# A change to a kernel

A Trainium2 kernel in raw Bass. Each change is traced through the code before it is run; then its result is given, and at the end why.

## The inputs

The reference program's inputs, by name, type and shape:

~~~text
L0_attn_h: float32 [2, 2048, 256]
L0_attn_gamma: float32 [256]
L0_attn_beta: float32 [256]
L0_attn_Wq: float32 [256, 1024]
L0_attn_bq: float32 [1024]
L0_attn_Wk: float32 [256, 1024]
L0_attn_bk: float32 [1024]
L0_attn_Wv: float32 [256, 1024]
L0_attn_bv: float32 [1024]
L0_attn_Wo: float32 [1024, 256]
L0_attn_bo: float32 [256]
L0_ffn_w_gate: int32 [768, 256]
L0_ffn_w_up: int32 [768, 256]
L0_ffn_w_down: int32 [256, 768]
~~~

## The kernel

This version passes the check below. Parts that the changes do not touch are left out, as marked.

~~~python
from contextlib import ExitStack
import concourse.bass as bass
from concourse import mybir
ALU = mybir.AluOpType
ACT = mybir.ActivationFunctionType
AX = mybir.AxisListType
F32 = mybir.dt.float32
F32R = mybir.dt.float32r
BF16 = mybir.dt.bfloat16
I32 = mybir.dt.int32
P = 128
BATCH, SEQ, DM = 2, 2048, 256
HEADS, DK = 16, 64
HALF = DK // 2
HID = 768
PAIRS = HEADS // 2
TT = SEQ // P
KC = DM // P
MC = HID // P
QKV = 3 * P
TG = 4
GROUPS = TT // TG
NB = 512
BLOCKS = SEQ // NB
OC = HEADS * DK // P
# ... lines 26 to 28 left out
MASKED = -1e30
UNITS = [(b, j, max(0, j - 4 * b) * P) for b in range(BLOCKS) for j in range(4 * b + 4)]
# ... lines 31 to 48 stand in the diff
        def sb(name, shape, dt):
            return ctx.enter_context(nc.sbuf_tensor(name, shape, dt))
        def sem(name):
            return ctx.enter_context(nc.semaphore(name))
        cos_sb = sb("cos_sb", [P, SEQ], F32)
        sin_sb = sb("sin_sb", [P, SEQ], F32)
# ... lines 55 to 58 left out
        ones_f = sb("ones_f", [P, DK], F32)
# ... lines 60 to 63 left out
        b_qk = sb("b_qk", [P, 2, 2], F32)
# ... lines 65 to 76 left out
        ln_inv = sb("ln_inv", [P, TG], F32)
        pause = sb("pause", [P, 1], F32)
        with ExitStack() as ctx_attn:
            def sba(name, shape, dt):
                return ctx_attn.enter_context(nc.sbuf_tensor(name, shape, dt))
            hn = sba("hn", [P, 2, KC, SEQ], F32R)
# ... lines 83 to 90 stand in the diff
            v1 = sba("v1", [P, TT, P], F32)
            aux = sba("aux", [P, NB], F32R)
            o_sum = sba("o_sum", [P, NB], F32)
            r_t = sba("r_t", [P, NB], F32)
            r_b = sba("r_b", [P, NB], F32)
            o_n = sba("o_n", [P, NB], F32)
# ... lines 97 to 104 stand in the diff
        wo_raw = sb("wo_raw", [P, OC * DM], F32)
        silu_g = [wo_raw[:, 512 * i:512 * (i + 1)] for i in range(2)]
        hid_f = [wo_raw[:, 512 * i:512 * (i + 1)] for i in range(2, 4)]
        wo_raw = wo_raw[:, :]
        wo_hl = split_sb("wo_hl", OC * DM)
        wg_raw = sb("wg_raw", [P, KC * HID], I32)[:, :]
        wu_raw = sb("wu_raw", [P, KC * HID], I32)[:, :]
        wd_raw = sb("wd_raw", [P, MC * DM], I32)[:, :]
        wg_hl = split_sb("wg_hl", KC * HID)
        wu_hl = split_sb("wu_hl", KC * HID)
# ... lines 115 to 134 stand in the diff
        z_ps = ctx.enter_context(nc.psum_tensor("z_ps", [P, TG * DM], F32))[:, :]
        gu_bank = [gu_ps[:, i, :] for i in range(4)]
# ... lines 137 to 148 left out
        a_lo = sem("a_lo")
        w_in = sem("w_in")
        b_in = sem("b_in")
        w_hi = sem("w_hi")
# ... lines 153 to 160 stand in the diff
        qk_lo = sem("qk_lo")
        v_proj = sem("v_proj")
        v_done = sem("v_done")
        m_scored = sem("m_scored")
        maxed = sem("maxed")
# ... lines 166 to 168 left out
        aux_done = sem("aux_done")
        scored = sem("scored")
        exped = sem("exped")
        summed = sem("summed")
        pv_done = sem("pv_done")
        o_out = sem("o_out")
        r_done = sem("r_done")
        r_turned = sem("r_turned")
# ... lines 177 to 210 left out
        FIRST, MIDDLE, LAST = "first", "middle", "last"
# ... lines 212 to 217 left out
        def group_units(g):
            return range(GU * g, GU * g + GU)
# ... lines 220 to 224 left out
        def _(sp):
# ... lines 226 to 248 left out
            with sp.Fori(0, BATCH) as b:
                def load_ffn(dst, src, k, done):
                    sp.dma_start(dst.rearrange("p (k n) -> p k n", k=k),
                                 src.rearrange("(k p) n -> p k n", p=P)).then_inc(done, 16)
# ... lines 253 to 258 left out
                                 .rearrange("a (t p) d -> p (a t) d", p=P)).then_inc(hg_in, 16)
                def store_out(rows):
# ... lines 261 to 272 stand in the diff
                    sp.dma_start(attn[bass.ds(b, 1), bass.ds(head_rows, P), blk * NB:(blk + 1) * NB]
                                 .rearrange("a p n -> (a p) n"), o_n[:, :]).then_inc(o_stored, 16)
# ... lines 275 to 299 stand in the diff
                sp.wait_ge(w_lo, split)
# ... lines 301 to 307 stand in the diff
                sp.wait_ge(o_stored, all_stored)
                load_o(0)
                with sp.Fori(0, GROUPS - 1) as g:
                    c = b * GROUPS + g
                    split_o, added = sp.snap(c * OC + OC), sp.snap(c + 1)
                    next_rows = sp.snap(g * (TG * P) + TG * P)
# ... lines 314 to 322 left out
                with sp.Fori(0, GROUPS - 1) as g:
                    done, rows = sp.snap(b * GROUPS + g + 2), sp.snap(g * (TG * P))
                    sp.wait_ge(tile_done, done)
# ... lines 326 to 329 left out
            sp.wait_ge(w_in, 48 * (BATCH * PAIRS + 1))
            sp.wait_ge(b_in, 32 * (BATCH * PAIRS + 1))
            sp.wait_ge(out_stored, 16 * BATCH * GROUPS + 16)
        @block.gpsimd
        def _(pool):
            pool.wait_ge(primed, 1)
            with pool.Fori(0, BATCH) as b:
# ... lines 337 to 359 stand in the diff
        def _(act):
            act.wait_ge(const_in, 16 * 8)
# ... lines 362 to 366 left out
            with act.Fori(0, BATCH) as b:
                def weights(n):
                    act.wait_ge(w_in, n * 48 + 48)
                    if n is not pair_0:
# ... lines 371 to 388 stand in the diff
                def evict_o(n, blk):
                    act.wait_ge(pv_done, n * NG + (BLOCK_ENDS[blk] + 1))
                    act.wait_ge(normed, n * BLOCKS + (blk + 1))
# ... lines 392 to 401 stand in the diff
                      .then_inc(exped, 1)
                def attn_hi(c, k, first):
                    act.wait_ge(o_in, c * 16 + 16)
                    if not first:
                        act.wait_ge(y_done, c)
                    nc.scalar.activation(o_t[0][:, 512 * k:512 * (k + 1)], o_raw[:, k, :], ACT.Copy).then_inc(c_hi, 1)
                def split_ffn(n):
# ... lines 409 to 413 left out
                    nc.scalar.activation(dst[0], raw, ACT.Copy).then_inc(cw_hi, 1)
                def pair(kind, it, par, pr):
# ... lines 416 to 433 stand in the diff
                act.wait_ge(out_stored, b * (16 * GROUPS) + 16)
                weights(pair_0)
                def affine(i):
                    g, k = i // KC, i % KC
                    act.wait_ge(a_turned, b * 8 + (i + 1))
                    if i >= 2:
                        act.wait_ge(a_lo, b * 8 + (i - 1))
                    nc.scalar.activation(hn_f[i % 2], a_bank[i % 2], ACT.Identity,
                                         bias=bet[:, k:k + 1], scale=gam[:, k:k + 1]).then_inc(a_affine, 1)
                    act.wait_ge(a_affine, b * 8 + (i + 1))
                    nc.scalar.activation(hn[:, 0, k, 512 * g:512 * (g + 1)], hn_f[i % 2], ACT.Copy)\
# ... lines 445 to 462 stand in the diff
                def root(n):
                    act.wait_ge(ln_eps, n + 1)
                    nc.scalar.activation(ln_dev[:, :], ln_mv[:, :, 1], ACT.Sqrt).then_inc(ln_std, 1)
                def ffn_hi(c, turns):
                    act.wait_ge(ln_rows, c * TG + TG)
                    nc.scalar.activation(x1_keep, x1_g, ACT.Copy).then_inc(x_kept, 1)
                    for k in range(KC):
                        act.wait_ge(x_turned, c * KC + (k + 1))
# ... lines 471 to 506 left out
        def _(dve):
# ... lines 508 to 539 left out
            with dve.Fori(0, BATCH) as b:
                def weights(n):
                    dve.wait_ge(w_hi, n + 1)
                    nc.vector.tensor_tensor(w_hl[:, 1, :, :], w_raw[:, :, :, :].rearrange("p k j n -> p k (j n)"),
                                            w_hl[:, 0, :, :].bitcast(F32), ALU.subtract).then_inc(w_lo, 1)
                def maximum(n, m):
                    t, c, w = MUNITS[m]
                    dve.wait_ge(m_scored, n * NM + (m + 1))
                    parts = t // TG + 1
                    dst = mc[:, t // TG, t % TG, :] if parts == 1 else mpart[:, t % 2, :, c]
                    nc.vector.tensor_reduce(dst, m_ps[:, :, 0:w], AX.X, ALU.max, negate=True).then_inc(maxed, 1)
                    if parts > 1 and c == parts - 1:
                        dve.wait_ge(maxed, n * NM + (m + 1))
                        nc.vector.tensor_reduce(mc[:, t // TG, t % TG, :], mpart[:, t % 2, :, 0:parts],
                                                AX.X, ALU.min).then_inc(m_rows, 1)
                def spread(n, blk, first=False):
                    if blk == 0:
                        dve.wait_ge(maxed, n * NM + TG)
                    else:
                        dve.wait_ge(m_rows, n * (TT - TG) + TG * blk)
                    if not first:
# ... lines 561 to 563 left out
                def values(n, c, par, i):
# ... lines 565 to 590 stand in the diff
                    dve.wait_ge(r_inv, n * BLOCKS + (blk + 1))
                    nc.vector.transpose(r_b[:, :], r_i[:, :].unsqueeze(2).broadcast_to([P, NB // 32, 32])).then_inc(r_back, 1)
                def divide(n, blk):
# ... lines 594 to 596 left out
                    nc.vector.tensor_tensor(o_n[:, :], o_sum[:, :], r_b[:, :], ALU.mult).then_inc(normed, 1)
# ... lines 598 to 606 left out
                def pair(kind, it, par, pr):
# ... lines 608 to 630 stand in the diff
                dve.wait_ge(out_stored, b * (16 * GROUPS) + 16)
                weights(n)
                def rest(i):
                    g, k = i // KC, i % KC
                    dve.wait_ge(a_hi, b * 8 + (i + 1))
                    nc.vector.tensor_tensor(hn[:, 1, k, 512 * g:512 * (g + 1)], hn_f[i % 2],
                                            hn[:, 0, k, 512 * g:512 * (g + 1)].bitcast(F32), ALU.subtract)\
# ... lines 638 to 671 stand in the diff
                    for t in range(TG):
                        nc.vector.bn_stats(ln_stat[:, t, :], x[:, t * DM:(t + 1) * DM]).then_inc(ln_stats, 1)
# ... lines 674 to 678 left out
                    nc.vector.tensor_scalar(ln_mv[:, :, 1], ln_mv[:, :, 1], EPS, None, ALU.add).then_inc(ln_eps, 1)
# ... lines 680 to 682 left out
                    for t in range(TG):
                        nc.vector.tensor_scalar(x[:, t * DM:(t + 1) * DM], x[:, t * DM:(t + 1) * DM],
                                                ln_mv[:, t, 0:1], ln_inv[:, t:t + 1],
                                                ALU.subtract, ALU.mult).then_inc(rows_done, 1)
                def add_residual(c, first):
                    dve.wait_ge(hg_in, c * 16 + 16)
                    dve.wait_ge(y_done, c + 1)
                    if not first:
                        dve.wait_ge(x_kept, c)
                        dve.wait_ge(x_turned, c * KC)
# ... lines 693 to 765 left out
        def _(pe):
            def product(dst, lhs, rhs, first=True, last=True):
                nc.tensor.matmul(dst, lhs[0], rhs[0], start=first, stop=False)
                nc.tensor.matmul(dst, lhs[1], rhs[0], start=False, stop=False)
                return nc.tensor.matmul(dst, lhs[0], rhs[1], start=False, stop=last)
# ... lines 771 to 773 left out
            with pe.Fori(0, BATCH) as b:
                def turn_input(i):
                    g, k = i // KC, i % KC
# ... lines 777 to 780 left out
                    for j in range(TG):
# ... lines 782 to 796 stand in the diff
                        for k in range(KC):
                            last = product(v_bank[i][:, t * P:(t + 1) * P], [hn[:, x, k, here] for x in range(2)],
                                           [w_hl[:, x, k, 2 * P:3 * P] for x in range(2)],
                                           first=(k == 0), last=(k == KC - 1))
                    last.then_inc(v_proj, 1)
# ... lines 802 to 808 stand in the diff
                        last = nc.tensor.matmul(m_ps[:, a, 0:w], qk[par][rows, 0, q], qk[par][rows, 1, k],
                                                start=True, stop=not diag)
                    if diag:
                        for x in range(2):
                            for a, rows in enumerate(halves):
                                last = nc.tensor.matmul(m_ps[:, a, w - P + DK * x:w - P + DK * (x + 1)],
                                                        mask_b[rows, 2 + x, :], id_b[rows, :], start=False, stop=x == 1)
                    last.then_inc(m_scored, 1)
                def scores(kind, it, par, u):
                    blk, j, q0 = UNITS[u]
                    if kind is not FIRST or u >= 2:
# ... lines 820 to 826 stand in the diff
                    diag = j >= 4 * blk
                    for a, rows in enumerate(halves):
                        nc.tensor.matmul(dst[a], qk[par][rows, 1, k], qk[par][rows, 0, q], start=True, stop=False)
                    for a, rows in enumerate(halves):
                        nc.tensor.matmul(dst[a], qk[par][rows, 1, k], qk[par][rows, 2, q], start=False, stop=False)
                    for a, rows in enumerate(halves):
                        nc.tensor.matmul(dst[a], qk[par][rows, 3, k], qk[par][rows, 0, q], start=False, stop=False)
                    for a, rows in enumerate(halves):
                        last = nc.tensor.matmul(dst[a], ones_r[rows, :], aux[rows, q0:NB], start=False, stop=not diag)
                    if diag:
                        for x in range(2):
                            for a, rows in enumerate(halves):
                                last = nc.tensor.matmul(s_ps[:, two + a, q0 + DK * x:q0 + DK * (x + 1)],
                                                        mask_b[rows, x, :], id_b[rows, :], start=False, stop=x == 1)
                    last.then_inc(scored, 1)
                def turn_maxima(n, blk):
                    pe.wait_ge(mz_done, n * BLOCKS + (blk + 1))
                    for t in range(TG):
                        last = nc.tensor.transpose(x_ps[:, t * P:(t + 1) * P], mz[:, t, :], id_f[:, :])
                    last.then_inc(m_turned, 1)
                def weigh(kind, it, par, g):
                    for u in group_units(g):
                        blk, j, q0 = UNITS[u]
                        n = 4 * blk + 4
                        pe.wait_ge(exped, it * NU + (u + 1))
                        if j == 0:
                            pe.wait_ge(v_done, it * BLOCKS + (blk + 1))
                            if blk > 0 or kind is not FIRST:
                                pe.wait_ge(o_out, it * BLOCKS + blk)
                        for a, rows in enumerate(halves):
                            last = nc.tensor.matmul(o_ps[rows, q0:NB], v[par][:, j, rows], pt[:, u % SLOTS, a, q0:NB],
# ... lines 858 to 949 stand in the diff
                weigh(LAST, last_pair, 1, NG - 1)
                pe.wait_ge(r_turned, last_pair * BLOCKS + 3)
                sums(last_pair, BLOCKS - 1)
                def project_out(c, t0, t1):
                    for t in range(t0, t1):
                        for k in range(OC):
                            last = product(y_ps[:, t * DM:(t + 1) * DM],
                                           [x[:, 512 * k + t * P:512 * k + (t + 1) * P] for x in o_t],
                                           [x[:, k * DM:(k + 1) * DM] for x in wo_hl],
                                           first=(k == 0), last=(k == OC - 1))
                    if t1 == TG:
                        last.then_inc(y_done, 1)
                def turn_x1(c):
                    pe.wait_ge(ln_rows, c * TG + TG)
                    for k in range(KC):
# ... lines 965 to 967 left out
                        last.then_inc(x_turned, 1)
# ... lines 969 to 1047 left out
~~~

## The check

Each version is built for the chip and then run in the instruction-level simulator with its race detector on. The run must end, and the outputs must be finite and agree with the reference within bounds. A version can fail by a data race, a semaphore race, a deadlock, NaN or inf, wrong values, a read of memory that it has not written, or a refusal by the build. The simulator fills memory that was never written with NaN and refuses most reads of bytes that still belong to an earlier tile.

## Change 1, to the kernel above

~~~diff
--- before.py
+++ after.py
@@ -31,18 +31,21 @@
 NU = len(UNITS)
 MUNITS = [(t, c, min(NB, (t + 1) * P - c * NB)) for t in range(TT) for c in range(t // 4 + 1)]
 NM = len(MUNITS)
-GU = 4
+GU = 2
 NG = NU // GU
 AHEAD = 16
-SLOTS = 2 * GU
+SLOTS = 5
 def units_to(b):
     return sum(4 * a + 4 for a in range(b))
+XUSE = {0: "R3", 1: "M1", 2: "R0", 3: "Q0", 4: "K0", 5: "M2", 6: "R1", 7: "Q1", 8: "K1", 9: "V0", 10: "Q2", 11: "M3",
+        12: "R2", 13: "K2", 14: "V1", 15: "Q3", 16: "V2", 17: "K3", 18: "V3", 19: "M0"}
+SUMMED = {g: int(x[1]) for g, x in XUSE.items() if x[0] == "R"}
+TURN_M = {g: int(x[1]) for g, x in XUSE.items() if x[0] == "M"}
+PIECE = {g: (int(x[1]), "QK".index(x[0])) for g, x in XUSE.items() if x[0] in "QK"}
+VALUES = {g: int(x[1]) for g, x in XUSE.items() if x[0] == "V"}
+EVICTED = {(g + 1) % NG: blk for g, blk in SUMMED.items()}
 BLOCK_ENDS = [(units_to(b + 1) - 1) // GU for b in range(BLOCKS)]
-TURN_M = {0: 1, 2: 2, 5: 3, 9: 0}
-CHUNK = {2: 0, 4: 1, 6: 2, 8: 3}
-SUMMED = {1: 0, 3: 1, 6: 2, 0: 3}
-EVICTED = {2: 0, 4: 1, 7: 2, 1: 3}
-FFN_SPLIT = {5: 0, 6: 1, 7: 2, 8: 3}
+FFN_SPLIT = {9: 0, 11: 1, 13: 2, 15: 3}
 def postln_block_kernel(nc, h, gamma, beta, wqkv, bqk, bv, wo, bo, wgate_t, wup_t, wdown_t,
                         cos, sin, ident, masks, attn, out):
     with ExitStack() as ctx:
@@ -83,8 +86,9 @@
             qk0 = sba("qk0", [P, 4, SEQ], F32R)
             v0 = sba("v0", [P, TT, P], F32)
             w_hl = sba("w_hl", [P, 2, KC, QKV], F32R)
-            qr0 = sba("qr0", [P, 2, NB], F32)
-            rot0 = sba("rot0", [P, 2, NB], F32)
+            qr = sba("qr", [P, 2, NB], F32)
+            rot = sba("rot", [P, 2, NB], F32)
+            qc = sba("qc", [P, 2, 2, NB], F32)
             pt = sba("pt", [P, SLOTS, 2, NB], F32)
             acc = sba("acc", [P, 2, 2, NB], F32)
             qk1 = sba("qk1", [P, 4, SEQ], F32R)
@@ -97,8 +101,6 @@
         qk, v = [qk0, qk1], [v0, v1]
         h_all = pt[:, 0:4, :, :].rearrange("p s a n -> p (s a n)").rearrange("p (t d) -> p t d", t=TT)
         hn_f = [acc[:, i, 0, :] for i in range(2)]
-        qr = [qr0[:, :, :], pt[:, 4, :, :]]
-        rot = [rot0[:, :, :], pt[:, 5, :, :]]
         def split_sb(name, n):
             t = sb(name, [P, 2, n], F32R)
             return [t[:, 0, :], t[:, 1, :]]
@@ -115,20 +117,19 @@
         wd_hl = split_sb("wd_hl", MC * DM)
         h_g = sb("h_g", [P, TG * DM], F32)[:, :]
         x1_keep = sb("x1_keep", [P, TG * DM], F32)[:, :]
+        x1_g = sb("x1_g", [P, TG * DM], F32)[:, :]
+        out_g = sb("out_g", [P, TG * DM], F32)[:, :]
         o_raw = sb("o_raw", [P, OC, 512], F32)
         o_t = split_sb("o_t", OC * 512)
         x1_t = split_sb("x1_t", KC * 512)
         hid_t = split_sb("hid_t", MC * 512)
-        x1_g = sb("x1_g", [P, TG * DM], F32)[:, :]
-        out_g = sb("out_g", [P, TG * DM], F32)[:, :]
         with ExitStack() as ctx_ps:
             s_ps = ctx_ps.enter_context(nc.psum_tensor("s_ps", [P, 4, NB], F32))
             m_ps = ctx_ps.enter_context(nc.psum_tensor("m_ps", [P, 2, NB], F32))
             o_ps = ctx_ps.enter_context(nc.psum_tensor("o_ps", [P, NB], F32))
             x_ps = ctx_ps.enter_context(nc.psum_tensor("x_ps", [P, NB], F32))
-        q_bank = [m_ps[:, 0, :], s_ps[:, 0, :]]
-        k_bank = [m_ps[:, 1, :], s_ps[:, 1, :]]
-        v_bank = [x_ps[:, :], s_ps[:, 2, :]]
+        qk_bank = [[m_ps[:, 0, :], m_ps[:, 1, :]], [s_ps[:, 0, :], s_ps[:, 1, :]], [x_ps[:, :], x_ps[:, :]]]
+        v_bank = [x_ps[:, :], s_ps[:, 2, :], x_ps[:, :]]
         a_bank = [s_ps[:, 3, :], o_ps[:, :]]
         gu_ps = ctx.enter_context(nc.psum_tensor("gu_ps", [P, 4, 512], F32))
         y_ps = ctx.enter_context(nc.psum_tensor("y_ps", [P, TG * DM], F32))[:, :]
@@ -153,8 +154,8 @@
         w_lo = sem("w_lo")
         qk_proj = sem("qk_proj")
         qk_raw = sem("qk_raw")
-        rot_in = sem("rot_in")
-        rot_first = [sem(f"rot_first{i}") for i in range(2)]
+        rot_in = [[sem(f"rot_in{a}{i}") for i in range(2)] for a in range(2)]
+        cos_done = sem("cos_done")
         rope_mul = sem("rope_mul")
         roped = sem("roped")
         qk_hi = sem("qk_hi")
@@ -261,12 +262,12 @@
                     sp.dma_start(out[bass.ds(b, 1), bass.ds(rows, TG * P), :]
                                  .rearrange("a (t p) d -> p (a t) d", p=P),
                                  out_g.rearrange("p (t d) -> p t d", t=TG)).then_inc(out_stored, 16)
-                def swap_halves(n, c, i, swapped):
-                    done = sp.snap((n * BLOCKS + c) * 2 + 2)
+                def swap_halves(n, c, a):
+                    done = sp.snap((n * BLOCKS + c) * 2 + (a + 1))
                     sp.wait_ge(qk_raw, done)
                     for p in range(0, P, HALF):
                         q = p + HALF if p % DK == 0 else p - HALF
-                        sp.dma_start(rot[i][p:p + HALF, :, :], qr[i][q:q + HALF, :, :]).then_inc(swapped, 16)
+                        sp.dma_start(rot[p:p + HALF, a, :], qr[q:q + HALF, a, :]).then_inc(rot_in[a][c % 2], 16)
                 def store_attn(it, head_rows, blk):
                     done = sp.snap(it * BLOCKS + (blk + 2))
                     sp.wait_ge(normed, done)
@@ -275,25 +276,26 @@
                 def pair(kind, it, par, pr):
                     rows = sp.snap(pr * P)
                     for g in range(NG):
-                        if g == 0 and kind is not LAST:
+                        if g == 2 and kind is not LAST:
                             split, coming, cols = sp.snap(it + 2), sp.snap(pr + 2), sp.snap(pr * P + 2 * P)
                             sp.wait_ge(w_lo, split)
                             load_w(cols)
                             load_b(coming, cols, par)
+                        if g in PIECE and kind is not LAST:
+                            swap_halves(it + 1, *PIECE[g])
                         if g == 1 and kind is not FIRST:
                             store_attn(it - 1, sp.snap(pr * P - P), BLOCKS - 1)
                         if g == 1 and kind is LAST:
                             turned, split = sp.snap(it * NG), sp.snap(it * BLOCKS + BLOCKS)
+                            halves_split = sp.snap(it * (2 * BLOCKS) + 2 * BLOCKS)
                             sp.wait_ge(pv_done, turned)
-                            sp.wait_ge(qk_lo, split)
+                            sp.wait_ge(qk_lo, halves_split)
                             sp.wait_ge(v_done, split)
                             load_ffn(wo_raw, wo, OC, wo_in)
                             load_ffn(wg_raw, wgate_t, KC, cw_in)
                             load_ffn(wu_raw, wup_t, KC, cw_in)
                             load_ffn(wd_raw, wdown_t, MC, cw_in)
                             load_h(0)
-                        if g in CHUNK and kind is not LAST:
-                            swap_halves(it + 1, CHUNK[g], 0, rot_in)
                         if g in EVICTED and g != 1:
                             store_attn(it, rows, EVICTED[g])
                 split = sp.snap(b * PAIRS + 1)
@@ -301,7 +303,8 @@
                 load_w(P)
                 load_b(1, P, 1)
                 for c in range(BLOCKS):
-                    swap_halves(b * PAIRS, c, c % 2, rot_first[c % 2])
+                    for a in range(2):
+                        swap_halves(b * PAIRS, c, a)
                 each_pair(sp, pair, b)
                 store_attn(b * PAIRS + (PAIRS - 1), (PAIRS - 1) * P, BLOCKS - 1)
                 all_stored = sp.snap(b * (16 * BLOCKS * PAIRS) + (16 * BLOCKS * PAIRS + 16))
@@ -337,23 +340,23 @@
                 def pair(kind, it, par, pr):
                     for u in range(NU):
                         blk, j, q0 = UNITS[u]
-                        sums = acc[:, blk % 2, :, q0:NB]
-                        probs = pt[:, u % SLOTS, :, q0:NB]
                         if j == 0 and blk > 0:
                             continue
                         pool.wait_ge(exped, it * NU + (u + 1))
                         if j <= 1 and (kind is not FIRST or blk >= 2):
                             pool.wait_ge(r_done, it * BLOCKS + (blk - 1))
-                        if j == 0:
-                            nc.gpsimd.tensor_tensor(acc[:, 0, :, 0:P], probs[:, :, 0:P],
-                                                    ones_f[:, 0:1].unsqueeze(1).broadcast_to([P, 2, P]), ALU.mult)\
-                              .then_inc(summed, 1)
-                        elif j == 1:
-                            nc.gpsimd.tensor_tensor(sums, pt[:, (u - 1) % SLOTS, :, q0:NB], probs, ALU.add)\
-                              .then_inc(summed, 2 if blk > 0 else 1)
-                        else:
-                            pool.wait_ge(summed, it * NU + u)
-                            nc.gpsimd.tensor_tensor(sums, sums, probs, ALU.add).then_inc(summed, 1)
+                        for a in range(2):
+                            sums = acc[:, blk % 2, a, q0:NB]
+                            probs = pt[:, u % SLOTS, a, q0:NB]
+                            if j == 0:
+                                nc.gpsimd.tensor_tensor(acc[:, 0, a, 0:P], probs[:, 0:P],
+                                                        ones_f[:, 0:1].broadcast_to([P, P]), ALU.mult).then_inc(summed, 1)
+                            elif j == 1:
+                                nc.gpsimd.tensor_tensor(sums, pt[:, (u - 1) % SLOTS, a, q0:NB], probs, ALU.add)\
+                                  .then_inc(summed, 3 if blk > 0 and a == 1 else 1)
+                            else:
+                                pool.wait_ge(summed, it * (2 * NU) + (2 * u + a - 1))
+                                nc.gpsimd.tensor_tensor(sums, sums, probs, ALU.add).then_inc(summed, 1)
                 pool.wait_ge(out_stored, b * (16 * GROUPS) + 16)
                 each_pair(pool, pair, b)
         @block.scalar
@@ -371,18 +374,18 @@
                         act.wait_ge(v_proj, n * BLOCKS)
                     nc.scalar.activation(w_hl[:, 0, :, :], w_raw[:, :, :, :].rearrange("p k j n -> p k (j n)"), ACT.Copy)\
                       .then_inc(w_hi, 1)
-                def chunk_raw(n, c, par, i, free=True):
-                    if c == 0:
+                def piece_raw(n, c, a, par, i, first=False):
+                    if c == 0 and a == 0:
                         act.wait_ge(b_in, n * 32 + 32)
-                    if free:
-                        act.wait_ge(qk_lo, n * BLOCKS + (c if i == 0 and free is True else c - 1))
-                    for a, bank in ((0, q_bank[i]), (1, k_bank[i])):
-                        act.wait_ge(qk_proj, (n * BLOCKS + c) * 2 + (a + 1))
-                        nc.scalar.activation(qr[i][:, a, :], bank, ACT.Identity, bias=b_qk[:, par, a:a + 1])\
-                          .then_inc(qk_raw, 1)
-                def chunk_hi(n, c, par, i):
-                    act.wait_ge(roped, n * BLOCKS + (c + 1))
-                    nc.scalar.activation(qk[par][:, 0:2, NB * c:NB * (c + 1)], qr[i], ACT.Copy).then_inc(qk_hi, 1)
+                    if not first:
+                        act.wait_ge(roped, n * (2 * BLOCKS) + (2 * c + a - 1))
+                    act.wait_ge(qk_proj, n * (2 * BLOCKS) + (2 * c + a + 1))
+                    nc.scalar.activation(qr[:, a, :], qk_bank[i][a], ACT.Identity, bias=b_qk[:, par, a:a + 1])\
+                      .then_inc(qk_raw, 1)
+                def piece_hi(n, c, a, par):
+                    act.wait_ge(roped, n * (2 * BLOCKS) + (2 * c + a + 1))
+                    nc.scalar.activation(qk[par][:, a, NB * c:NB * (c + 1)], qc[:, c % 2, a, :], ACT.Copy)\
+                      .then_inc(qk_hi, 1)
                 def shifts(n, blk):
                     act.wait_ge(m_turned, n * BLOCKS + (blk + 1))
                     nc.scalar.activation(aux[:, :], x_ps[:, :], ACT.Copy).then_inc(aux_done, 1)
@@ -392,10 +395,9 @@
                     nc.scalar.activation(o_sum[:, :], o_ps[:, :], ACT.Copy).then_inc(o_out, 1)
                 def exp_unit(kind, it, u):
                     blk, j, q0 = UNITS[u]
-                    if u % GU == 0 and (kind is not FIRST or u >= SLOTS):
-                        act.wait_ge(pv_done, it * NG + (u // GU - 1))
                     if kind is not FIRST or u >= SLOTS:
-                        act.wait_ge(summed, it * NU + (u - SLOTS + 1))
+                        act.wait_ge(pv_done, it * NG + ((u - SLOTS) // GU + 1))
+                        act.wait_ge(summed, it * (2 * NU) + 2 * (u - SLOTS + 1))
                     act.wait_ge(scored, it * NU + (u + 1))
                     two = 2 * (u % 2)
                     nc.scalar.activation(pt[:, u % SLOTS, :, q0:NB], s_ps[:, two:two + 2, q0:NB], ACT.Exp, scale=SCALE)\
@@ -416,18 +418,16 @@
                     for g in range(NG):
                         if g in EVICTED and (g != 1 or kind is not FIRST):
                             evict_o(it - 1 if g == 1 else it, EVICTED[g])
-                        if kind is FIRST and g == 1:
-                            act.wait_ge(qk_lo, it * BLOCKS + BLOCKS)
+                        if g - 2 in PIECE and kind is not LAST:
+                            piece_hi(it + 1, *PIECE[g - 2], 1 - par)
                         for u in group_units(g):
                             exp_unit(kind, it, u)
-                        if g - 1 in CHUNK and kind is not LAST:
-                            chunk_hi(it + 1, CHUNK[g - 1], 1 - par, 0)
                         if g == 0 and kind is not LAST:
                             weights(it + 1)
                         if g in TURN_M and (g != NG - 1 or kind is not LAST):
                             shifts(it + 1 if g == NG - 1 else it, TURN_M[g])
-                        if g in CHUNK and kind is not LAST:
-                            chunk_raw(it + 1, CHUNK[g], 1 - par, 0)
+                        if g in PIECE and kind is not LAST:
+                            piece_raw(it + 1, *PIECE[g], 1 - par, 2)
                         if g in FFN_SPLIT and kind is LAST:
                             split_ffn(FFN_SPLIT[g])
                 pair_0 = b * PAIRS
@@ -445,18 +445,25 @@
                       .then_inc(a_hi, 1)
                 for i in range(4):
                     affine(i)
-                chunk_raw(pair_0, 0, 0, 0, free=None)
+                for a in range(2):
+                    piece_raw(pair_0, 0, a, 0, 0, first=True)
                 affine(4)
                 affine(5)
-                chunk_raw(pair_0, 1, 0, 1, free=None)
+                for a in range(2):
+                    piece_raw(pair_0, 1, a, 0, 1)
                 affine(6)
                 affine(7)
-                chunk_hi(pair_0, 0, 0, 0)
-                chunk_raw(pair_0, 2, 0, 0, free="even")
-                chunk_hi(pair_0, 1, 0, 1)
-                chunk_raw(pair_0, 3, 0, 1)
-                chunk_hi(pair_0, 2, 0, 0)
-                chunk_hi(pair_0, 3, 0, 1)
+                for a in range(2):
+                    piece_hi(pair_0, 0, a, 0)
+                for a in range(2):
+                    piece_raw(pair_0, 2, a, 0, 0)
+                for a in range(2):
+                    piece_hi(pair_0, 1, a, 0)
+                for a in range(2):
+                    piece_raw(pair_0, 3, a, 0, 1)
+                for c in (2, 3):
+                    for a in range(2):
+                        piece_hi(pair_0, c, a, 0)
                 shifts(pair_0, 0)
                 each_pair(act, pair, b)
                 evict_o(b * PAIRS + (PAIRS - 1), BLOCKS - 1)
@@ -565,26 +572,35 @@
                     dve.wait_ge(v_proj, n * BLOCKS + (c + 1))
                     if c == 0:
                         dve.wait_ge(b_in, n * 32 + 32)
+                    if c == 0 and i == 2:
+                        dve.wait_ge(pv_done, n * NG - NG)
                     nc.vector.tensor_tensor(v[par][:, TG * c:TG * (c + 1), :],
                                             v_bank[i].rearrange("p (t n) -> p t n", t=TG),
                                             b_v[:, par, :].unsqueeze(1).broadcast_to([P, TG, P]), ALU.add)\
                       .then_inc(v_done, 1)
-                def rope(n, c, i):
+                def cosine(n, c, a, par, i):
+                    if c >= 2 or i == 2:
+                        dve.wait_ge(qk_lo, n * (2 * BLOCKS) + (2 * c + a - 3))
+                    dve.wait_ge(qk_raw, n * (2 * BLOCKS) + (2 * c + a + 1))
+                    nc.vector.scalar_tensor_tensor(qc[:, c % 2, a, :], qk_bank[i][a], b_qk[:, par, a:a + 1],
+                                                   cos_sb[:, NB * c:NB * (c + 1)], ALU.add, ALU.mult).then_inc(cos_done, 1)
+                def sine(n, c, a):
+                    i = 2 * c + a
+                    dve.wait_ge(rot_in[a][c % 2], n * (BLOCKS * 32) + 64 * (c // 2 + 1))
+                    nc.vector.tensor_tensor(rot[:, a, :], rot[:, a, :], sin_sb[:, NB * c:NB * (c + 1)], ALU.mult)\
+                      .then_inc(rope_mul, 1)
+                    dve.wait_ge(rope_mul, n * (2 * BLOCKS) + (i + 1))
+                    dve.wait_ge(cos_done, n * (2 * BLOCKS) + (i + 1))
+                    nc.vector.tensor_tensor(qc[:, c % 2, a, :], qc[:, c % 2, a, :], rot[:, a, :], ALU.add).then_inc(roped, 1)
+                def piece_lo(n, c, a, par):
                     here = slice(NB * c, NB * (c + 1))
-                    nc.vector.tensor_tensor(rot[i], rot[i], sin_sb[:, here].unsqueeze(1).broadcast_to([P, 2, NB]),
-                                            ALU.mult).then_inc(rope_mul, 1)
-                    nc.vector.tensor_tensor(qr[i], qr[i], cos_sb[:, here].unsqueeze(1).broadcast_to([P, 2, NB]),
-                                            ALU.mult).then_inc(rope_mul, 1)
-                    dve.wait_ge(rope_mul, (n * BLOCKS + c) * 2 + 2)
-                    nc.vector.tensor_tensor(qr[i], qr[i], rot[i], ALU.add).then_inc(roped, 1)
-                def chunk_lo(n, c, par, i):
-                    here = slice(NB * c, NB * (c + 1))
-                    dve.wait_ge(qk_hi, n * BLOCKS + (c + 1))
-                    nc.vector.tensor_tensor(qk[par][:, 2:4, here], qr[i], qk[par][:, 0:2, here].bitcast(F32),
+                    dve.wait_ge(qk_hi, n * (2 * BLOCKS) + (2 * c + a + 1))
+                    nc.vector.tensor_tensor(qk[par][:, 2 + a, here], qc[:, c % 2, a, :], qk[par][:, a, here].bitcast(F32),
                                             ALU.subtract).then_inc(qk_lo, 1)
-                def invert(n, blk):
+                def turn_sums(n, blk):
                     dve.wait_ge(r_done, n * BLOCKS + (blk + 1))
                     nc.vector.transpose(r_t[:, :], x_ps[:, :]).then_inc(r_turned, 1)
+                def invert(n, blk):
                     dve.wait_ge(r_turned, n * BLOCKS + (blk + 1))
                     nc.vector.reciprocal(r_i[:, :], r_t[:, :].rearrange("p (c i) -> p c i", i=32)[:, :, 0])\
                       .then_inc(r_inv, 1)
@@ -608,23 +624,24 @@
                     for g in range(NG):
                         ended = EVICTED.get(g) if g != 1 or kind is not FIRST else None
                         if ended is not None:
-                            invert(it - 1 if g == 1 else it, ended)
+                            turn_sums(it - 1 if g == 1 else it, ended)
+                        if g - 1 in PIECE and kind is not LAST:
+                            cosine(it + 1, *PIECE[g - 1], 1 - par, 2)
+                        if g - 1 in VALUES and kind is not LAST:
+                            values(it + 1, VALUES[g - 1], 1 - par, 2)
                         for m in group_maxima(kind, g):
                             maximum(it, m) if m < NM else maximum(it + 1, m - NM)
                         if g in TURN_M and (g != NG - 1 or kind is not LAST):
                             spread(it + 1 if g == NG - 1 else it, TURN_M[g])
+                        if g == 1 and kind is not LAST:
+                            weights(it + 1)
+                        if g - 1 in PIECE and kind is not LAST:
+                            sine(it + 1, *PIECE[g - 1])
                         if ended is not None:
+                            invert(it - 1 if g == 1 else it, ended)
                             divide(it - 1 if g == 1 else it, ended)
-                        if g - 1 in CHUNK and kind is not LAST:
-                            chunk_lo(it + 1, CHUNK[g - 1], 1 - par, 0)
-                        if g == 0 and kind is not LAST:
-                            weights(it + 1)
-                        if g in CHUNK and kind is not LAST:
-                            if g == 2 and kind is not FIRST:
-                                dve.wait_ge(pv_done, it * NG)
-                            values(it + 1, CHUNK[g], 1 - par, 0)
-                            dve.wait_ge(rot_in, ((b * (PAIRS - 1) + pr) * BLOCKS + (CHUNK[g] + 1)) * 64)
-                            rope(it + 1, CHUNK[g], 0)
+                        if g - 2 in PIECE and kind is not LAST:
+                            piece_lo(it + 1, *PIECE[g - 2], 1 - par)
                         if g in FFN_SPLIT and kind is LAST:
                             split_ffn(FFN_SPLIT[g])
                 n = b * PAIRS
@@ -638,34 +655,41 @@
                       .then_inc(a_lo, 1)
                 for i in range(4):
                     rest(i)
-                values(n, 0, 0, 0)
+                def unturned(c):
+                    for a in range(2):
+                        cosine(n, c, a, 0, c % 2)
+                    values(n, c, 0, c % 2)
+                def turned(c):
+                    for a in range(2):
+                        sine(n, c, a)
+                def remainders(c):
+                    for a in range(2):
+                        piece_lo(n, c, a, 0)
+                unturned(0)
+                turned(0)
                 rest(4)
                 rest(5)
-                dve.wait_ge(rot_first[0], b * 128 + 64)
-                rope(n, 0, 0)
-                values(n, 1, 0, 1)
+                unturned(1)
+                turned(1)
                 rest(6)
                 rest(7)
-                chunk_lo(n, 0, 0, 0)
-                dve.wait_ge(rot_first[1], b * 128 + 64)
-                rope(n, 1, 1)
+                remainders(0)
+                unturned(2)
                 for m in range(TG):
                     maximum(n, m)
-                values(n, 2, 0, 0)
-                chunk_lo(n, 1, 0, 1)
-                dve.wait_ge(rot_first[0], b * 128 + 128)
-                rope(n, 2, 0)
+                turned(2)
+                remainders(1)
+                unturned(3)
                 for m in range(TG, 3 * TG):
                     maximum(n, m)
-                values(n, 3, 0, 1)
-                chunk_lo(n, 2, 0, 0)
-                dve.wait_ge(rot_first[1], b * 128 + 128)
-                rope(n, 3, 1)
+                turned(3)
+                remainders(2)
                 for m in range(3 * TG, AHEAD):
                     maximum(n, m)
                 spread(n, 0, first=True)
-                chunk_lo(n, 3, 0, 1)
+                remainders(3)
                 each_pair(dve, pair, b)
+                turn_sums(b * PAIRS + (PAIRS - 1), BLOCKS - 1)
                 invert(b * PAIRS + (PAIRS - 1), BLOCKS - 1)
                 divide(b * PAIRS + (PAIRS - 1), BLOCKS - 1)
                 def norm(x, n, rows_done):
@@ -782,15 +806,14 @@
                         last = nc.tensor.transpose(a_bank[i % 2][:, j * P:(j + 1) * P],
                                                    h_all[:, TG * g + j, k * P:(k + 1) * P], id_f[:, :])
                     last.then_inc(a_turned, 1)
-                def project_qk(n, c, i):
+                def project(n, c, a, i):
                     here = slice(NB * c, NB * (c + 1))
-                    if c == 0:
+                    if c == 0 and a == 0:
                         pe.wait_ge(w_lo, n + 1)
-                    for a, bank in ((0, q_bank[i]), (1, k_bank[i])):
-                        for k in range(KC):
-                            last = product(bank, [w_hl[:, x, k, a * P:(a + 1) * P] for x in range(2)],
-                                           [hn[:, x, k, here] for x in range(2)], first=(k == 0), last=(k == KC - 1))
-                        last.then_inc(qk_proj, 1)
+                    for k in range(KC):
+                        last = product(qk_bank[i][a], [w_hl[:, x, k, a * P:(a + 1) * P] for x in range(2)],
+                                       [hn[:, x, k, here] for x in range(2)], first=(k == 0), last=(k == KC - 1))
+                    last.then_inc(qk_proj, 1)
                 def project_v(n, c, i):
                     for t in range(TG):
                         here = slice(NB * c + P * t, NB * c + P * (t + 1))
@@ -802,7 +825,7 @@
                 def maxima(n, par, m):
                     t, c, w = MUNITS[m]
                     if c == 0 and t % TG == 0:
-                        pe.wait_ge(qk_hi, n * BLOCKS + (t // TG + 1))
+                        pe.wait_ge(qk_hi, n * (2 * BLOCKS) + 2 * (t // TG + 1))
                     diag = c == t // TG
                     q, k = slice(t * P, (t + 1) * P), slice(NB * c, NB * c + w)
                     for a, rows in enumerate(halves):
@@ -820,7 +843,7 @@
                         pe.wait_ge(exped, it * NU + (u - 1))
                     if j == 0:
                         pe.wait_ge(aux_done, it * BLOCKS + (blk + 1))
-                        pe.wait_ge(qk_lo, it * BLOCKS + (blk + 1))
+                        pe.wait_ge(qk_lo, it * (2 * BLOCKS) + 2 * (blk + 1))
                     q, k = slice(NB * blk + q0, NB * (blk + 1)), slice(j * P, (j + 1) * P)
                     two = 2 * (u % 2)
                     dst = [s_ps[:, two + a, q0:NB] for a in range(2)]
@@ -858,92 +881,88 @@
                                                     start=(j == 0), stop=(j == n - 1), skip_group_check=True)
                     last.then_inc(pv_done, 1)
                 def sums(it, blk):
-                    pe.wait_ge(summed, it * NU + units_to(blk + 1))
+                    pe.wait_ge(summed, it * (2 * NU) + 2 * units_to(blk + 1))
                     for a, rows in enumerate(halves):
                         last = nc.tensor.matmul(x_ps[rows, :], ones_f[:, :], acc[:, blk % 2, a, :], start=True, stop=True)
                     last.then_inc(r_done, 1)
                 def pair(kind, it, par, pr):
                     nxt = kind is not LAST
+                    def shared_free(g):
+                        for before in range(g - 1, -2, -1):
+                            x = XUSE[before % NG]
+                            n, i = (it if before >= 0 else it - 1), int(x[1])
+                            if x[0] in "QKV" and nxt:
+                                if x[0] == "V":
+                                    pe.wait_ge(v_done, n * BLOCKS + (BLOCKS + i + 1))
+                                else:
+                                    pe.wait_ge(cos_done, n * (2 * BLOCKS) + (2 * BLOCKS + 2 * i + "QK".index(x[0]) + 1))
+                                return
+                            if x[0] == "M":
+                                own = n if before % NG < NG - 1 else n + 1
+                                pe.wait_ge(aux_done, own * BLOCKS + (i + 1))
+                                return
+                            if x[0] == "R" and (before > 0 or kind is not FIRST):
+                                own = n if before > 0 else n - 1
+                                pe.wait_ge(r_turned, own * BLOCKS + (i + 1))
+                                return
                     for g in range(NG):
                         ms = group_maxima(kind, g)
-                        for i, u in enumerate(group_units(g)):
-                            scores(kind, it, par, u)
-                            for m in ms[i:i + 1]:
-                                pe.wait_ge(maxed, it * NM + m)
-                                if i == 0 and g - 1 in CHUNK and nxt:
-                                    pe.wait_ge(qk_raw, (it * BLOCKS + (BLOCKS + CHUNK[g - 1])) * 2 + 2)
-                                maxima(it, par, m) if m < NM else maxima(it + 1, 1 - par, m - NM)
+                        us = group_units(g)
+                        for i in range(GU):
+                            if i == 0 and len(ms) > 0:
+                                pe.wait_ge(maxed, it * NM + ms[0])
+                                maxima(it, par, ms[0]) if ms[0] < NM else maxima(it + 1, 1 - par, ms[0] - NM)
+                            scores(kind, it, par, us[i])
+                        if len(ms) > 0:
+                            pe.wait_ge(maxed, it * NM + ms[1])
+                            maxima(it, par, ms[1]) if ms[1] < NM else maxima(it + 1, 1 - par, ms[1] - NM)
                         if g in TURN_M and (g != NG - 1 or nxt):
-                            if g == 2:
-                                pe.wait_ge(r_turned, it * BLOCKS + 1)
-                            elif g == 5 and nxt:
-                                pe.wait_ge(v_done, it * BLOCKS + (BLOCKS + 2))
-                            elif g == 5:
-                                pe.wait_ge(r_turned, it * BLOCKS + 2)
-                            elif g == 9:
-                                pe.wait_ge(v_done, it * BLOCKS + (BLOCKS + 4))
+                            shared_free(g)
                             turn_maxima(it + 1 if g == NG - 1 else it, TURN_M[g])
-                        if g in CHUNK and nxt:
-                            c = CHUNK[g]
-                            pe.wait_ge(maxed, it * NM + (ms[-1] + 1))
-                            project_qk(it + 1, c, 0)
-                            if c == 0 or c == 2:
-                                pe.wait_ge(aux_done, it * BLOCKS + (3 if c == 0 else 4))
-                            else:
-                                pe.wait_ge(r_turned, it * BLOCKS + (2 if c == 1 else 3))
-                            project_v(it + 1, c, 0)
+                        if g in PIECE and nxt:
+                            shared_free(g)
+                            project(it + 1, *PIECE[g], 2)
+                        if g in VALUES and nxt:
+                            shared_free(g)
+                            project_v(it + 1, VALUES[g], 2)
                         if g > 0:
                             weigh(kind, it, par, g - 1)
                         elif kind is not FIRST:
                             weigh(kind, it - 1, 1 - par, NG - 1)
                         if g in SUMMED and (g > 0 or kind is not FIRST):
-                            blk = SUMMED[g]
-                            if blk == 3:
-                                pe.wait_ge(aux_done, it * BLOCKS + 2)
-                            elif blk == 0 and kind is not FIRST:
-                                pe.wait_ge(r_turned, it * BLOCKS)
-                            elif blk == 0:
-                                pe.wait_ge(aux_done, it * BLOCKS + 2)
-                            elif nxt:
-                                pe.wait_ge(v_done, it * BLOCKS + (BLOCKS + (1 if blk == 1 else 3)))
-                            else:
-                                pe.wait_ge(aux_done, it * BLOCKS + (3 if blk == 1 else 4))
-                            sums(it - 1 if g == 0 else it, blk)
+                            shared_free(g)
+                            sums(it - 1 if g == 0 else it, SUMMED[g])
                 pe.wait_ge(out_stored, b * (16 * GROUPS) + 16)
                 n = b * PAIRS
                 for i in range(4):
                     turn_input(i)
-                pe.wait_ge(a_lo, b * 8 + 2)
-                project_qk(n, 0, 0)
-                project_v(n, 0, 0)
+                def project_chunk(c):
+                    pe.wait_ge(a_lo, b * 8 + 2 * (c + 1))
+                    if c >= 2:
+                        pe.wait_ge(cos_done, n * (2 * BLOCKS) + 2 * (c - 1))
+                        pe.wait_ge(v_done, n * BLOCKS + (c - 1))
+                    for a in range(2):
+                        project(n, c, a, c % 2)
+                    project_v(n, c, c % 2)
+                project_chunk(0)
                 turn_input(4)
                 turn_input(5)
-                pe.wait_ge(a_lo, b * 8 + 4)
-                project_qk(n, 1, 1)
-                project_v(n, 1, 1)
+                project_chunk(1)
                 turn_input(6)
                 turn_input(7)
-                pe.wait_ge(a_lo, b * 8 + 6)
-                pe.wait_ge(qk_raw, n * (2 * BLOCKS) + 2)
-                pe.wait_ge(v_done, n * BLOCKS + 1)
-                project_qk(n, 2, 0)
-                project_v(n, 2, 0)
-                pe.wait_ge(qk_raw, n * (2 * BLOCKS) + 6)
+                project_chunk(2)
+                pe.wait_ge(cos_done, n * (2 * BLOCKS) + 6)
                 for m in range(TG):
                     if m > 0:
                         pe.wait_ge(maxed, n * NM + m)
                     maxima(n, 0, m)
-                pe.wait_ge(a_lo, b * 8 + 8)
-                pe.wait_ge(qk_raw, n * (2 * BLOCKS) + 4)
-                pe.wait_ge(v_done, n * BLOCKS + 2)
-                project_qk(n, 3, 1)
-                project_v(n, 3, 1)
+                project_chunk(3)
                 for m in range(TG, AHEAD):
                     pe.wait_ge(maxed, n * NM + m)
                     maxima(n, 0, m)
                 pe.wait_ge(v_done, n * BLOCKS + 3)
                 turn_maxima(n, 0)
-                pe.wait_ge(qk_raw, n * (2 * BLOCKS) + 8)
+                pe.wait_ge(cos_done, n * (2 * BLOCKS) + 8)
                 pe.wait_ge(v_done, n * BLOCKS + 4)
                 each_pair(pe, pair, b)
                 last_pair = b * PAIRS + (PAIRS - 1)
~~~

### Trace

1. Hunks in diff order.
- Constants: GU 4 to 2, SLOTS 8 to 5, and the XUSE tables that schedule one user of `x_ps` per group. NU is 4+8+12+16 = 40, so NG = 20.
- SBUF: one `qr`, one `rot`, new `qc`, a shorter `pt`; `x1_g`/`out_g` move ahead of `o_raw`.
- Banks: `qk_bank`, `v_bank` gain index 2, both `x_ps`.
- Semaphores: four `rot_in`, new `cos_done`.
- SP: swaps per (chunk, a); load_w at g 2; FFN load waits.
- Pool: each sum split by head a; `summed` counts 80 per pair.
- ACT: `piece_raw`, `piece_hi`, new slot waits in `exp_unit`.
- DVE: `cosine`, `sine`, `piece_lo`, `turn_sums`, reordered pair and prologue.
- PE: `project`, `shared_free`, reordered group body and prologue.

2. Space and aliasing. From the attention base, hn ends at 32768, qk0 65536, v0 73728, w_hl 79872, qr 83968, rot 88064, qc 96256, pt 116736. In the FFN map, wd_hl ends at 79872, h_g 83968, x1_keep 88064, x1_g 92160, out_g 96256, o_raw 112640. So h_g lies on qr, and o_raw lies exactly on `h_all` (slots 0 to 3 of pt). Attention shrinks by 4096 bytes. Is the early h_g load safe? It follows `sp.wait_ge(qk_lo, halves_split)` with it*8+8, after every use of qr by that pair's pieces. `wo_raw` to `wd_raw` end at 43008, inside hn and qk0, which the LAST pair (par 1) does not use. The next batch's writes to qc follow `out_stored`. That place is sound.

3. qr and rot reuse. `piece_raw` waits roped >= 8n+2c+a-1, which is piece index 2c+a-2, the previous user of qr[:, a]. That piece's `sine` had waited for all four swap DMAs (64), so the DMA has finished reading. `rot_in[a][c % 2]` receives 128 per pair, and the wait 128n+64(c//2+1) is the full count. A second swap on that semaphore starts only after `qk_raw` of a later piece, which is after the first was consumed. No two swaps mix their increments.

4. qc. `cosine` waits qk_lo >= 8n+2c+a-3, index 2c+a-4, the same half two chunks back. For c=0, a=0 in a pair it is 8n-3: index 5 of the pair before, Q2 or K2 as it should be. The piece order by group is Q0 3, K0 4, Q1 7, K1 8, Q2 10, K2 13, Q3 15, K3 17, which agrees with the counts. The operand `qk_bank[i][a]` is the only PSUM input, as the Trainium skill's PSUM page demands of a VectorE instruction; the others are SBUF at partition 0. Legal.

5. ACT and DVE on bank x_ps. `piece_raw` reads it, then `cosine` waits `qk_raw` for that piece, so the reads do not meet. PE's next use goes through `shared_free`: at g=4 it finds Q0 at 3 and waits cos_done; at g=3 it finds R0 and waits r_turned; at g=10 it finds V0 and waits v_done. In the prologue chunk 2 waits cos_done 8n+2 and v_done 4n+1. Bank ownership closes.

6. Do the waits form a cycle? At g=4, PE's K0 needs cosine Q0 at DVE g=4, which needs ACT's piece_raw at g=3 and PE's Q0 at g=3. SP stores block 0 at g=3 before swapping K0; DVE's divide at g=3 comes before its sine at g=4. At g=13 SP swaps K2 before its store, and DVE's sine for it is at 14. SP's load at g=2 needs w_lo from DVE g=1. In the prologue piece_raw chunk 1 needs `turned(0)`, which DVE reaches before `rest(4)`. No cycle appears. `group_maxima` is left out.

7. `summed` arithmetic. Block 0: u=0 gives 1+1, u=1 gives 1+1. A later block: j=0 gives nothing, j=1 gives 1+3. Total 80. An add at j>=2 waits 2u+a-1: at u=2, a=0 it waits 3, met by (1, a=0); a=1 waits 4, met by (1, a=1). For u=6 (block 1, j=2) the waits 11 and 12 are met when (5, a=1) brings the count from 9 to 12. The accumulation chain is right.

8. Slot reuse by `exp_unit`. The PE side: unit 5 waits pv_done it*20+1, group 0, which read slots 0 and 1. Unit 0 of a later pair waits it*20-2, whose last group is 17, holding unit 35 in slot 0. Unit 3 waits it*20, group 19, unit 38 in slot 3. These are right. The Pool side is `summed >= it*80 + 2*(u-SLOTS+1)`. For unit 6 that is 4, so slot 1's reader is done. For unit 9 (slot 4, unit 4, j=0 of block 1) it is 10, reached only when unit 5's a=1 adds 3 and lands on 12, so the pair read of slots 4 and 0 is covered. For unit 5 it is 2.

9. Who reads slot 0 in block 0? Unit 0 copies `probs[:, 0:P]`, giving 2 increments. Unit 1 then reads it again: `nc.gpsimd.tensor_tensor(sums, pt[:, (u - 1) % SLOTS, a, q0:NB], probs, ALU.add)` with u=1 and q0=128, that is slot 0, columns 128 to 511, both heads. Those two instructions bring summed to 3 and 4. Unit 5 is (blk 1, j 1, q0 0) and writes all 512 columns of slot 0, `pt[:, u % SLOTS, :, q0:NB]`, after only 2. The write may thus start while Pool has yet to read slot 0 for unit 1.

10. Does another path order them? Unit 5 also waits `scored` 6. Before that score, within the pair, PE has waited on exped, aux_done, qk_lo, v_done, maxed and mz_done, and in later pairs also on r_turned and o_out; the only PE wait on `summed` is in `sums`. Block 0's `sums` runs at the end of g=2 (`"R0"` at 2), after `scores` of units 4 and 5 in the same group. R3 at g=0 waits it*80, the former pair only. ACT's earlier waits are pv_done, the slot waits, m_turned for block 1 and, in later pairs, the eviction of the former pair's block 3 (normed from its block 2); none reaches Pool's unit 1. DVE waits for no `summed`, and its `r_done` waits before this point concern earlier pairs' sums.

11. Was the old distance covered? Old unit 8 also waited a count of 1, but its score stood in group 2, behind `sums` of block 0 at old g=1, where PE waited summed for all 4 units. That indirect order goes away with SUMMED's move to g=2 and SLOTS = 5.

12. Weighing. The bookkeeping for banks, qc, rot and FFN aliases holds. One fault is found: ACT's exp of unit 5 writes slot 0 of pt with nothing ordering it after Pool's read of slot 0 in unit 1, in the first pair already. Pool will often be ahead in time, so values may come out right, but a detector working on ordering would report it. The forecast is a data race in SBUF on pt between ScalarE and GpSimd.

Verdict before the run: it fails with a data race (chance of passing: 13 in 100).

### Result

The version failed with a data race.

~~~text
RaceCondition: Single-core race (core 0)
WRITE(pt) without proper synchronization with prior op READ(pt) which is Pool instruction #8, but this WRITE is only synchronized with Pool instructions through #7.
Prior Instruction I-755 :  PL TensorTensor wait:S[exped]>=R[Pool_tmp_752] out=[dt.float32@acc_set+128:[[2048, 128], [1, 384]]] in=[dt.float32@pt_set+128:[[5120, 128], [1, 384]], dt.float32@pt_set+1152:[[5120, 128], [1, 384]]] op=AluOpType.add  update:S[summed]++1
Current Instruction I-2528 : ACT Activation wait:S[scored]>=R[Activation_tmp_2525] out=[dt.float32@pt_set:[[5120, 128], [1, 1024]]] in=[dt.float32@s_ps_set+1024:[[2048, 128], [1, 1024]], 0, 0.125, 0] func=ActivationFunctionType.Exp  update:S[exped]++1
~~~

## Trying a fix

Steps 9 and 10 found this fault. The reader I-755 is unit 1's add for head 0: `acc` from column 128, slots 0 and 1 of `pt`. The writer I-2528 is unit 5's exp into slot 0. It is covered only through Pool #7, unit 0's last copy, so it must wait for unit 1's two adds.

~~~diff
--- before.py
+++ after.py
@@ -398,5 +398,5 @@
                     if kind is not FIRST or u >= SLOTS:
                         act.wait_ge(pv_done, it * NG + ((u - SLOTS) // GU + 1))
-                        act.wait_ge(summed, it * (2 * NU) + 2 * (u - SLOTS + 1))
+                        act.wait_ge(summed, it * (2 * NU) + 2 * (u - SLOTS + (2 if u == SLOTS else 1)))
                     act.wait_ge(scored, it * NU + (u + 1))
                     two = 2 * (u % 2)
~~~

Unit 5 now waits for it*80+4, which comes only after both heads of unit 1 have read slot 0. Unit 1 needs `exped` 2 and, in later pairs, an earlier pair's `r_done`, so no cycle arises. Later blocks are covered already: unit 4's wait of 10 is met only by the jump to 12, and units 12 and 24 repeat this. No space or total changes. The remaining risk is a second fault in the large reordering, partly through left-out lines. Chance of passing: 82 in 100.

The patched version passed the check.

The pass confirms that unit 5's wait was the missing order; the patched version was not run on a chip. The patch cures the fault with one count and keeps the whole change, including SLOTS = 5. It gives up only unit 5's chance to start before unit 1's adds end. The forecast's "unit 4's wait of 10" is misnamed: unit 9 waits for 10, to reuse unit 4's slot. The check reports no other fault.

## Why change 1 failed

A slot may be overwritten only after its last reader, and a wait for at least a count proves only the increments that make up that count. Both rules show in the code and the message. Before the change, block 0's `sums` on PE gave the missing order indirectly. A chip is exposed too: the Trainium skill's architecture page says engines synchronize only through semaphores.

The trace in hindsight. The forecast was right. Steps 9 and 10 decided it: the second reader of slot 0, then the absence of another ordering path.

Step 4 is false at "index 5 of the pair before, Q2 or K2": a wait for 8n-3 is the fifth count of the former pair, index 4, Q2, as the step's own formula 2c+a-4 gives. The conclusion on `qc` stands.

Step 10's list of ACT's earlier waits is incomplete: `weights(it + 1)` at g=0 also waits `w_in` and `v_proj`. Neither follows Pool's unit 1, so the step's conclusion stands.

Steps 6 and 10 lean on left-out lines (`group_maxima`, part of DVE). The patched version keeps the schedule and passed, so the simulator found no cycle in step 6's order.

To carry over. When slots or summing order change, list every later instruction that reads a slot, and check that the count the overwriting engine waits for cannot be reached before the last of them, or that another chain of waits puts the write after them. A wait that was too weak may have been covered by an indirect order through another engine's queue that the change moves.
